# A change to a kernel

A Trainium2 kernel in raw Bass. Each change is traced through the code before it is run; then its result is given, and at the end why.

## The inputs

From the reference program:

~~~python
kernel_name = 'mk_gnn_ffn_d4_gnn_r16_95bd05'
~~~

The reference program's inputs, by name, type and shape:

~~~text
x: float32 [3125, 256]
src: int32 [50000]
dst: int32 [50000]
edge_attr_256: float32 [50000, 256]
L0_gnn_W_lin: float32 [256, 256]
L0_gnn_b_lin: float32 [256]
L0_gnn_W_gat: float32 [256, 256]
L0_gnn_attn_l: float32 [8, 32]
L0_gnn_attn_r: float32 [8, 32]
L0_gnn_gat_bias: float32 [256]
L0_ffn_router_w: float32 [32, 256]
L0_ffn_router_b: float32 [32]
L0_ffn_W1: float32 [32, 256, 64]
L0_ffn_b1: float32 [32, 64]
L0_ffn_W2: float32 [32, 64, 256]
L0_ffn_b2: float32 [32, 256]
L1_gnn_W1: float32 [256, 256]
L1_gnn_b1: float32 [256]
L1_gnn_W2: float32 [256, 256]
L1_gnn_b2: float32 [256]
L1_gnn_W3: float32 [256, 256]
L1_gnn_b3: float32 [256]
L1_gnn_W4: float32 [8, 256]
L1_gnn_b4: float32 [8]
L1_gnn_W5: float32 [8, 256]
L1_gnn_b5: float32 [8]
L1_ffn_Wr: float32 [256, 8]
L1_ffn_br: float32 [8]
L1_ffn_W1: float32 [8, 256, 512]
L1_ffn_b1: float32 [8, 512]
L1_ffn_W2: float32 [8, 512, 256]
L1_ffn_b2: float32 [8, 256]
L1_ffn_gamma: float32 [256]
L1_ffn_beta: float32 [256]
L2_gnn_W1: float32 [4, 256, 512]
L2_gnn_b1: float32 [4, 512]
L2_gnn_bn1_gamma: float32 [4, 512]
L2_gnn_bn1_beta: float32 [4, 512]
L2_gnn_W2: float32 [4, 512, 256]
L2_gnn_b2: float32 [4, 256]
L2_gnn_bn2_gamma: float32 [4, 256]
L2_gnn_bn2_beta: float32 [4, 256]
L2_ffn_Wg: float32 [256, 8]
L2_ffn_bg: float32 [8]
L2_ffn_bias: float32 [8]
L2_ffn_W1: float32 [8, 256, 512]
L2_ffn_b1: float32 [8, 512]
L2_ffn_W2: float32 [8, 512, 256]
L2_ffn_b2: float32 [8, 256]
L3_gnn_W: float32 [256, 256]
L3_gnn_att_src: float32 [8, 32]
L3_gnn_att_dst: float32 [8, 32]
L3_gnn_bias: float32 [256]
L3_gnn_ln_gamma: float32 [256]
L3_gnn_ln_beta: float32 [256]
L3_ffn_attention_mask: float32 [8, 1, 1, 256]
L3_ffn_wr: float32 [256, 1]
L3_ffn_br: float32 [1]
L3_ffn_w1: float32 [256, 1024]
L3_ffn_b1: float32 [1024]
L3_ffn_w2: float32 [1024, 256]
L3_ffn_b2: float32 [256]
~~~

## The kernel

This version passes the check below. Parts that the changes do not touch are left out, as marked.

~~~python
from contextlib import ExitStack, contextmanager
import numpy as np
import concourse.bass as bass
from concourse import mybir
F32 = mybir.dt.float32
I32 = mybir.dt.int32
U32 = mybir.dt.uint32
BF16 = mybir.dt.bfloat16
U16 = mybir.dt.uint16
ALU = mybir.AluOpType
ACT = mybir.ActivationFunctionType
AX = mybir.AxisListType
ENGINE = mybir.EngineType
N, E, D = 3125, 50000, 256
P = 125
T = N // P
EP = 128
CS = -(-E // EP)
# ... lines 19 to 21 left out
QUAD = 4
RING = 64
LOOPS = CS // RING
S = -(-(CS + T - 1) // QUAD) * QUAD
TAIL = S - LOOPS * RING
BANKS = 8
RUNS = 16
RC = -(-CS // RUNS)
C = RUNS * RC
RUN = RC * EP
EPAD = C * EP
NOWHERE = 8192
BLOCKS = 8
BC = RUN // BLOCKS
PAIR = 2 * P
TH = -(-T // 2)
EH = TH * H
WINDOW = 2 * 128 - H
EDGE_COLS = 512
GRP = 5
BODY_TILES = 3
SEAT_BODIES = 19
SEAT_TILES = SEAT_BODIES * BODY_TILES
# ... lines 45 to 54 stand in the diff
class Tools:
    def __init__(self, steps, loads=()):
        self.steps, self.loads = steps, loads
class Steps:
    def __init__(self, eng, sem):
        self.eng, self.sem, self.n, self.i, self.per = eng, sem, 0, None, 0
    def mark(self, ins):
        ins.then_inc(self.sem, 1)
        self.n += 1
        return self.n
# ... lines 65 to 67 left out
    def wait(self, n=None):
        self.eng.wait_ge(self.sem, self.value(n))
    def then(self, ins):
        self.mark(ins)
        self.wait()
    @contextmanager
    def loop(self, count, per):
        start = self.n
        with self.eng.Fori(0, count) as i:
            self.i, self.per = i, per
            yield i
            assert self.n - start == per, (self.n - start, per)
        self.i, self.n = None, start + count * per
def at(i, n):
    return bass.ds(i * n, n)
class Stage:
# ... lines 84 to 91 left out
    def sb(self, name, shape, dt=F32):
        return self.ctx.enter_context(self.nc.sbuf_tensor(f"{self.name}_{name}", shape, dt))
    def ps(self, name, shape, dt=F32):
        return self.ctx.enter_context(self.nc.psum_tensor(f"{self.name}_{name}", shape, dt))
    def sem(self, name):
        number = self.g.first_sem + len(self.taken)
        self.taken.append(number)
        return self.ctx.enter_context(self.nc.semaphore(f"{self.name}_{name}", number))
    def sems(self, name, n):
        return [self.sem(f"{name}{i}") for i in range(n)]
    def gathers(self, n, count, first=0):
        numbers = range(first, first + n)
        got = [self.g.gather_sems[i] for i in numbers], [self.g.gathered[i] for i in numbers]
        for k, i in enumerate(numbers):
            self.g.gathered[i] += 16 * (count[k] if isinstance(count, list) else count)
        return got
    def dram(self, name, shape, dt=F32):
        return self.nc.dram_tensor(f"{self.name}_{name}", shape, dt, kind="Internal").ap()
    def block(self):
        return self.nc.Block()
def for_quads(eng, quad):
    with eng.Fori(0, LOOPS) as i:
        for j in range(0, RING, QUAD):
            quad(i * RING, j)
    for j in range(0, TAIL, QUAD):
        quad(LOOPS * RING, j)
# ... lines 118 to 128 left out
def a_body_ahead(eng, ahead, behind):
    last = T // GRP - 1
# ... lines 131 to 138 left out
def in_turns(eng, *stages):
    last = T // GRP - 1
# ... lines 141 to 161 left out
def load_steps(nc, eng, table, s, n, most):
    return nc.values_load_multi_w_load_instructions(table[0:1, bass.ds(s, n)], engines=(eng,), min_val=0, max_val=most,
                                                    skip_runtime_bounds_check_because="the tables are clamped where they are made")[1]
def row(ap):
    return ap.rearrange("(a n) -> a n", a=1)
# ... lines 167 to 172 left out
def spread(ap, p=P):
    n = ap.shape[0]
    return bass.AP(ap.tensor, ap.offset, [[0, p], [1, n]])
def prepare(nc, g, A):
    with Stage(nc, g, "prep") as st:
        PS = S // 4
        thr = st.sb("thr", [T, 1])
        first_i = st.sb("first_i", [1, CS], I32)
        first = st.sb("first", [1, CS])
        ones = st.sb("ones", [T, 128])
        past = st.sb("past", [T, CS])
        kio = st.sb("kio", [128, CS])
        begin = st.sb("begin", [128, CS])
        sio = st.sb("sio", [PS, 4])
        junk = st.sb("junk", [128, CS])
# ... lines 188 to 194 stand in the diff
        dst_f = st.sb("dst_f", [PS, 4, EP])
        win_i = st.sb("win_i", [128, RUN + 2], I32)
        win = st.sb("win", [128, RUN + 2])
        last_i = st.sb("last_i", [P, C], I32)
        last = st.sb("last", [P, C])
        node = st.sb("node", [P, T])
        chunk_f = st.sb("chunk_f", [P, T])
        chunk_i = st.sb("chunk_i", [P, T], I32)
        chunk_dst = st.sb("chunk_dst", [P, T, EP], I32)
# ... lines 204 to 206 left out
        zeros = st.sb("zeros", [EP, C * H])
        zero_tiles = C * H // D
        b1 = st.ps("b1", [T, CS])
        b2 = st.ps("b2", [128, CS])
        tp = [st.ps(f"tp{j}", [128, 128]) for j in range(2)]
        pid, window, head, head_f, pid_f, src_i, src_f, high, both, w1, w4 = prep_lookup(nc, g, st, A)
# ... lines 213 to 215 left out
        k_dram = st.dram("k", (PS, 4), I32)
        t_dram = st.dram("t", (PS, 4), I32)
        x_in, small_in, win_in, rows_in = st.sem("x_in"), st.sem("small_in"), st.sem("win_in"), st.gathers(4, 1)[0]
        tabs_out, tabs_in, made = st.sem("tabs_out"), st.sem("tabs_in"), st.sem("made")
        spread_first, summed, dv, steps_known = st.sem("spread_first"), st.sem("summed"), st.sem("dv"), st.sem("steps_known")
        node_in, node_set, chunks_known, last_in, zeroed = st.gathers(GRP, T // GRP, 8)[0], st.sem("node_set"), st.sem("chunks_known"), st.sem("last_in"), st.sem("zeroed")
        first_ready, past_ready, rows_ready, turned, wset = st.sem("first_ready"), st.sem("past_ready"), st.sem("rows_ready"), st.sem("turned"), st.sem("wset")
        with st.block() as block:
            @block.sync
            def _(sp):
                sp.dma_start(first_i[:], row(A["dst_by_place"][0, 0:CS])).then_inc(small_in, 16)
                sp.dma_start(g.ident[:], A["ident"]).then_inc(small_in, 16)
                sp.dma_start(g.src_e[:], A["src_by_place"].bitcast(U32)).then_inc(small_in, 16)
                sp.dma_start(last_i[:], spread(A["dst_by_place"][EP - 1, :])).then_inc(last_in, 16)
                sp.dma_start(src_i[:], A["src"].rearrange("(q c) -> q c", c=BC)).then_inc(pair_in, 16)
# ... lines 231 to 233 left out
                sp.dma_start(g.first_rows[0:EPAD, :].rearrange("(p c) h -> p (c h)", p=EP), zeros[:]).then_inc(zeroed, 16)
                seat_tiles = g.seats.rearrange("(s p) d -> p s d", p=P)
                for s in range(0, SEAT_TILES, zero_tiles):
                    n = min(zero_tiles, SEAT_TILES - s)
                    sp.dma_start(seat_tiles[:, s:s + n, :], zeros[0:P, 0:n * D].rearrange("p (s d) -> p s d", d=D)).then_inc(zeroed, 16)
# ... lines 239 to 243 left out
                for r in range(RUNS):
                    lo, n, off = r * RUN - 1, RUN + 2, 0
                    if r == 0:
                        lo, n, off = 0, n - 1, 1
# ... lines 248 to 264 left out
            def _(pool):
                pool.iota(node[:], pattern=[[P, T]], base=0, channel_multiplier=1,
                          allow_small_or_imprecise_dtypes=True).then_inc(node_set, 1)
                pool.iota(thr[:], pattern=[[0, 1]], base=P, channel_multiplier=P,
                          allow_small_or_imprecise_dtypes=True).then_inc(made, 1)
# ... lines 270 to 400 left out
        dv, var_ready, sd_ready = st.sem("dv"), st.sem("var_ready"), st.sem("sd_ready")
# ... lines 402 to 422 left out
            def _(act):
                act.wait_ge(var_ready, 1)
                act.activation(sd[:], var[:], ACT.Sqrt, bias=eps[:]).then_inc(sd_ready, 1)
def sum_rows(nc, g, name, table, acc):
    with Stage(nc, g, name) as st:
        rows = st.sb("rows", [EP, RING, D])
        hot, part = hots(nc, g, st)
        landed, hot_ready, summed, added = (st.sem(n) for n in ("landed", "hot_ready", "summed", "added"))
        rows_in, before = ring_gathers(st)
        with st.block() as block:
            @block.gpsimd
            def _(pool):
                gather_chunks(pool, g, table, rows, rows_in, summed)
            @block.sync
            def _(sp):
                def quad(s, j):
                    if chunks_in(s, j):
                        wait_for_rows(sp, rows_in, before, s, j)
                        sp.sem_inc(landed, chunks_in(s, j))
                for_quads(sp, quad)
            @block.vector
            def _(v):
                v.sem_inc(added, BANKS)
                for_quads_ahead(v, lambda s, j: make_hot(v, g, hot, s, j, hot_ready),
                                lambda s, j: add_parts(nc, v, g, acc, part, D, s, j, summed, added))
            @block.tensor
            def _(pe):
                multiply_steps(nc, pe, g, hot, part, rows, D, hot_ready, added, landed, summed)
# ... lines 451 to 455 left out
        adj = st0.dram("adj", (T, 128, T * P))
# ... lines 457 to 475 left out
                def _(sp):
                    load_layer(sp, A, 0, w1, w2, cols, w_in)
                    for q in range(UNITS_HELD):
                        load_adjacency(sp, g, adj, ring, 0, 0, q)
                    sp.wait_ge(w_in, 48)
# ... lines 481 to 491 left out
W = 3 * P
# ... lines 493 to 497 left out
    last = T // GRP - 1
# ... lines 499 to 534 left out
        turn = st.sb("turn", [128, 2, KD, W])
# ... lines 536 to 540 left out
        summed, turn_ready, z_done, z_out = (st.sem(n) for n in ("summed", "turn_ready", "z_done", "z_out"))
        stats, dv, var_ready, sd_ready, used, w_in = (st.sem(n) for n in ("stats", "dv", "var_ready", "sd_ready", "used", "w_in"))
# ... lines 543 to 623 left out
        stats, dv, var_ready, sd_ready = (st.sem(n) for n in ("stats", "dv", "var_ready", "sd_ready"))
# ... lines 625 to 664 left out
        tp = [st.ps(f"tp{j}", [P, 512]) for j in range(GRP)]
        hid_ready, turned, put = (st.sem(n) for n in ("hid_ready", "turned", "put"))
# ... lines 667 to 703 left out
        pool.indirect_dma_start(out=g.first_rows, out_offset=bass.IndirectOffsetOnAxis(ap=g.first_row[:, t:t + 1], axis=0),
                                in_=values[:, t, :], in_offset=None).then_inc(done, 16)
# ... lines 706 to 712 left out
            firsts_in, block_ready, turned, put, gated = (st.sem(n) for n in ("firsts_in", "block_ready", "turned", "put", "gated"))
# ... lines 714 to 716 left out
                def _(sp):
                    sp.dma_start(firsts[:], g.first_rows[0:EPAD, :].rearrange("(p c) h -> p c h", p=EP)).then_inc(firsts_in, 16)
# ... lines 719 to 749 left out
        hot_ready, looked_up, picked, added, put, mixed, extra_in = (
            st.sem(n) for n in ("hot_ready", "looked_up", "picked", "added", "put", "mixed", "extra_in"))
        places_in = st.sems("places_in", LOADS)
        ring.rows_in, ring.before = ring_gathers(st)
# ... lines 754 to 766 left out
            def _(pool):
                if extra is not None:
                    pool.wait_ge(extra_in, 16)
                    pool.tensor_tensor(logit[:], logit[:], more[:], ALU.add).then_inc(mixed, 1)
                gather_first(pool, g, table, ring)
# ... lines 772 to 827 left out
    inner, outer, empty = (ALU.add, ALU.max, -BIG) if op == "max" else (ALU.mult, ALU.add, 0.0)
    with Stage(nc, g, name) as st:
        gates = st.sb("gates", [128, 2])
        rows = st.sb("rows", [1, 4, 128])
        carry = st.sb("carry", [1, 2, 128])
        col = st.sb("col", [128, 2])
        rp = st.ps("rp", [1, 512])
        cp = st.ps("cp", [128, 512])
        dv, ends, turned, carried, spread_out = (st.sem(n) for n in ("dv", "ends", "turned", "carried", "spread_out"))
        first = st.sb("first", [128, RUN]) if out_b is None else None
# ... lines 838 to 892 left out
                dv, before_exp, exps = st.sem("dv"), st.sem("before_exp"), st.sem("exps")
                with st.block() as block:
                    @block.vector
                    def _(v):
                        q = Steps(v, dv)
                        body(v, q)
                        v.sem_inc(before_exp, 1)
                    if tag == "exp":
                        @block.scalar
                        def _(act):
                            act.wait_ge(before_exp, 1)
                            act.activation(logit[:], logit[:], ACT.Exp).then_inc(exps, 1)
# ... lines 905 to 931 left out
            turned, put, dv = st.sem("turned"), st.sem("put"), st.sem("dv")
# ... lines 933 to 936 left out
                def _(pe):
                    for m, (x, n, c) in enumerate(blocks):
                        if m >= 4:
                            pe.wait_ge(put, m - 3)
                        pe.transpose(tp[m % 4][:, 0:128], x[:, c * EP:(c + 1) * EP], g.ident[:]).then_inc(turned, 1)
# ... lines 942 to 951 left out
def sum_heads(nc, g, name, table, ring, weight, acc, edge=None):
    WH = weight.shape[2]
    PARTS_HELD = BANKS // 2 if edge is not None else BANKS
    SLOTS, LAST = 4, RUN - LOOPS * EDGE_COLS
    QUADS = RING // QUAD
    with Stage(nc, g, name) as st:
        rows, rows_in, before = ring.rows, ring.rows_in, ring.before
        hot = st.sb("hot", [EP, BANKS, P])
        part = [st.ps(f"part{j}", [P, 512]) for j in range(PARTS_HELD)]
        hot_ready, weight_ready, msg_ready, summed, added = (
            st.sem(n) for n in ("hot_ready", "weight_ready", "msg_ready", "summed", "added"))
        cleared = st.sem("cleared")
# ... lines 964 to 966 left out
            own = st.ps("own", [128, 512])
# ... lines 968 to 990 left out
            def _(pool):
                gather_chunks(pool, g, table, rows, rows_in, summed, RING)
# ... lines 993 to 1058 left out
        tp = [st.ps(f"tp{j}", [128, 512]) for j in range(2)]
# ... lines 1060 to 1065 left out
        kept = st.sem("kept")
        (sent,), (before,) = st.gathers(1, T)
# ... lines 1068 to 1085 left out
            def _(pool):
                to_first_edges(pool, g, ends_ready, 2, ends[:, :, H:], sent)
# ... lines 1088 to 1179 left out
            ends = st.sb("ends", [P, T, 2 * H])
# ... lines 1181 to 1196 left out
                def _(sp):
                    sp.dma_start(bias[:], spread(A["L0_gnn_gat_bias"])).then_inc(b_in, 16)
# ... lines 1199 to 1215 left out
        ends = st0.sb("ends", [P, T, 2 * H])
# ... lines 1217 to 1232 left out
            own, most, edge_scale, own_scale, den = (st.sb(n, [P, T, H]) for n in ("own", "most", "edge_scale", "own_scale", "den"))
# ... lines 1234 to 1238 left out
                def _(sp):
                    sp.dma_start(bias[:], spread(A["L3_gnn_bias"])).then_inc(b_in, 16)
                    for t in range(0, T, GRP):
                        sp.dma_start(feat[:, t:t + GRP, :], table.rearrange("(t p) d -> p t d", p=P)[:, t:t + GRP, :]).then_inc(feat_in, 16)
                @block.scalar
                def _(act):
                    act.wait_ge(before_exp, 1)
                    act.activation(edge_scale[:], edge_scale[:], ACT.Exp).then_inc(exps, 1)
                    act.activation(own_scale[:], own_scale[:], ACT.Exp).then_inc(exps, 1)
# ... lines 1248 to 1278 left out
        c_in, dv = st.sem("c_in"), st.sem("dv")
        with st.block() as block:
            @block.sync
            def _(sp):
                sp.dma_start(gb[:, 0, :], spread(gamma)).then_inc(c_in, 16)
                sp.dma_start(gb[:, 1, :], spread(beta)).then_inc(c_in, 16)
# ... lines 1285 to 1300 left out
        rows, rows_in, before = ring.rows, ring.rows_in, ring.before
        own = st.sb("own", [EP, RING // 2, D])
        hot, part = hots(nc, g, st)
        hot_ready, mixed, msg_ready, summed, added = (st.sem(n) for n in ("hot_ready", "mixed", "msg_ready", "summed", "added"))
        own_in = st.sems("own_in", RING // 2 // QUAD)
        cleared = st.sem("cleared")
# ... lines 1307 to 1320 left out
            def _(pool):
                gather_chunks(pool, g, table, rows, rows_in, summed, RING)
            @block.sync
            def _(sp):
                for c in range(0, CS, QUAD):
                    n = min(QUAD, CS - c)
                    if c >= OWN:
                        sp.wait_ge(mixed, c + n - OWN)
                    sp.dma_start(own[:, c % OWN:c % OWN + n, :], feats_v[:, c:c + n, :]).then_inc(own_in[c % OWN // QUAD], 16)
# ... lines 1330 to 1366 left out
            ends = st1.sb("ends", [P, T, 2 * H])
# ... lines 1368 to 1381 left out
        b1 = st.sb("b1", [128, KD])
# ... lines 1383 to 1387 left out
        rows = st.sb("rows", [P, T, D])
        pp = [st.ps(f"pp{k}", [128, 512]) for k in range(KD)]
        bp = st.ps("bp", [1, 512])
        tp = [st.ps(f"tp{j}", [128, 512]) for j in range(2)]
        ep = [st.ps(f"ep{j}", [P, 512]) for j in range(2)]
        ends_kept = st.sem("ends_kept")
        w_in, made, proj_done, proj_ready, dv, normed, x_turned, x_t_ready, kept, e_done, e_out, out = (
            st.sem(n) for n in ("w_in", "made", "proj_done", "proj_ready", "dv", "normed", "x_turned", "x_t_ready", "kept", "e_done", "e_out", "out"))
        (sent,), (before,) = st.gathers(1, T)
# ... lines 1397 to 1413 left out
            def _(pool):
                to_first_edges(pool, g, e_out, 1, ends[:, :, H:], sent)
# ... lines 1416 to 1484 left out
        tp = [st.ps(f"tp{j}", [128, 512]) for j in range(2)]
        sp_ = [st.ps(f"sp{j}", [P, 512]) for j in range(2)]
        ap_ = [st.ps(f"ap{j}", [P, 512]) for j in range(2)]
        w_in, normed, turned, x_t_ready, done, taken, own_put, alone_put, bent, x_added, dv = (
            st.sem(n) for n in ("w_in", "normed", "turned", "x_t_ready", "done", "taken", "own_put", "alone_put", "bent", "x_added", "dv"))
# ... lines 1490 to 1492 left out
            def _(sp):
                sp.dma_start(w23[:, :, 0:D], A["L1_gnn_W2_t"].rearrange("(k p) n -> p k n", p=128)).then_inc(w_in, 16)
                sp.dma_start(w23[:, :, D:], A["L1_gnn_W3_t"].rearrange("(k p) n -> p k n", p=128)).then_inc(w_in, 16)
                sp.dma_start(w1[:], A["L1_gnn_W1_t"].rearrange("(k p) n -> p k n", p=128)).then_inc(w_in, 16)
                for n, v in enumerate((A["L1_gnn_b2"], A["L1_gnn_b3"], A["L1_gnn_b1"])):
                    sp.dma_start(b[:, n, :], spread(v)).then_inc(w_in, 16)
# ... lines 1499 to 1564 left out
def nodes_turned(nc, g, name, x_t, heads, head_out, width, bias=None):
# ... lines 1566 to 1569 left out
        part = st.sb("part", [128, GRP, KD, P])
        tp = [st.ps(f"tp{j}", [128, 512]) for j in range(2)]
        hp = [st.ps(f"hp{j}", [P, 512]) for j in range(2)]
        w_in, normed, turned, part_ready, kept, done, out = (
            st.sem(n) for n in ("w_in", "normed", "turned", "part_ready", "kept", "done", "out"))
        with st.block() as block:
            @block.sync
            def _(sp):
                if heads is not None:
                    sp.dma_start(w[:], heads).then_inc(w_in, 16)
                    sp.dma_start(b[:], spread(bias)).then_inc(w_in, 16)
# ... lines 1581 to 1633 left out
        hid_done, hid_ready, taken, put, dv = (st.sem(n) for n in ("hid_done", "hid_ready", "taken", "put", "dv"))
# ... lines 1635 to 1691 left out
        turn = st.sb("turn", [128, GRP, KD, P])
        tp = [st.ps(f"tp{j}", [128, 512]) for j in range(3)]
        hp = [st.ps(f"hp{j}", [P, 512]) for j in range(3)]
        w_in, normed, turned, turn_ready, kept, done, out = (
            st.sem(n) for n in ("w_in", "normed", "turned", "turn_ready", "kept", "done", "out"))
# ... lines 1697 to 1756 left out
        place = st.sb("place", [P, GRP, 2])
        den = st.sb("den", [P, T])
        dv, waited, gap_ready, exp_ready = (st.sem(n) for n in ("dv", "waited", "gap_ready", "exp_ready"))
# ... lines 1760 to 1793 left out
                def _(act):
                    act.wait_ge(gap_ready, 1)
                    act.activation(share[:, :, 1], share[:, :, 1], ACT.Exp).then_inc(exp_ready, 1)
def seats(nc, g, name, mask, seat, expert_of, experts, top):
    TE = T * experts
    with Stage(nc, g, name) as st:
        both = st.sb("both", [P, TE])
        pid = st.sb("pid", [P, 1])
        before = st.sb("before", [P, P])
        ones = st.sb("ones", [P, P])
# ... lines 1804 to 1810 left out
        ends = st.sb("ends", [P, experts])
# ... lines 1812 to 1815 left out
        passed = st.sb("passed", [1, SEAT_BODIES * 4, experts])
# ... lines 1817 to 1823 left out
            def _(pool):
                pool.iota(pid[:], pattern=[[0, 1]], base=0, channel_multiplier=1, allow_small_or_imprecise_dtypes=True).then_inc(made, 1)
                pool.iota(starts[:], pattern=[[P, T]], base=0, channel_multiplier=0, allow_small_or_imprecise_dtypes=True).then_inc(made, 1)
                pool.iota(number[:], pattern=[[BODY_TILES, SEAT_BODIES], [1, 4]], base=0, channel_multiplier=0,
                          allow_small_or_imprecise_dtypes=True).then_inc(made, 1)
                pool.memset(ones[:], 1.0).then_inc(made, 1)
# ... lines 1830 to 1906 left out
                    def _(pool):
                        for n in range(top):
                            for t in range(T):
                                pool.indirect_dma_start(out=g.seats, out_offset=bass.IndirectOffsetOnAxis(ap=seat[:, n, t:t + 1], axis=0),
                                                        in_=rows[:, t, :], in_offset=None).then_inc(sent, 16)
                    @block.sync
                    def _(sp):
                        sp.wait_ge(g.weights_in, g.weights_due)
                        sp.wait_ge(sent, before + 16 * top * T)
        expert_tiles(nc, g, f"{name}_ffn", expert_of, w1s, b1s, w2s, b2s, results, experts, hidden, HM, FB)
        seats_back(nc, g, f"{name}_back", seat, share, results, top, relu)
def expert_tiles(nc, g, name, expert_of, w1s, b1s, w2s, b2s, results, experts, hidden, HM, FB):
    BT = BODY_TILES
# ... lines 1920 to 2011 left out
def seats_back(nc, g, name, seat, share, results, top, relu):
    PLACES = 8
# ... lines 2014 to 2043 left out
def moe_all(nc, g, A):
    EX, F = A["L1_ffn_W1"].shape[0], A["L1_ffn_W1"].shape[2]
# ... lines 2046 to 2097 left out
                def _(act):
                    for n, x in enumerate((p, r, share)):
                        act.wait_ge(exp_in, n + 1)
                        act.activation(x[:], x[:], ACT.Exp).then_inc(exp_out, 1)
# ... lines 2102 to 2216 left out
                def _(pool):
                    pool.iota(pid[:], pattern=[[0, 1]], base=0, channel_multiplier=1, allow_small_or_imprecise_dtypes=True).then_inc(made, 1)
                @block.tensor
                def _(pe):
                    pe.transpose(rp[:, 0:P], weight[:, :, 0], g.ident[0:P, 0:P]).then_inc(turned, 1)
# ... lines 2222 to 2274 left out
def gather_chunks(pool, g, table, rows, rows_in, summed, first=0):
    for c in range(first, CS):
        if c >= RING and c % QUAD == 0:
            pool.wait_ge(summed, min(c + QUAD - 1, CS - 1) - RING + T)
        pool.indirect_dma_start(out=rows[:, c % RING, 0:D], out_offset=None, in_=table,
                                in_offset=bass.IndirectOffsetOnAxis(ap=g.src_e[:, c:c + 1], axis=0),
# ... lines 2281 to 2286 left out
def make_hot(v, g, hot, s, j, hot_ready):
    k = j % BANKS
    v.tensor_tensor(hot[:, k:k + QUAD, :], g.iota[0:EP, 0:P].unsqueeze(1).to_broadcast([EP, QUAD, P]),
                    g.place_s[:, bass.ds(s + j, QUAD)].unsqueeze(2).to_broadcast([EP, QUAD, P]), ALU.is_equal).then_inc(hot_ready, QUAD)
def add_parts(nc, v, g, acc, part, width, s, j, summed, added):
    held = len(part)
    accf = acc[:].rearrange("p t w -> p (t w)")
    for k, t in enumerate(load_steps(nc, ENGINE.DVE, g.tile_of, s + j, QUAD, T - 1), j):
        v.wait_ge(summed, s + (k + 1))
        v.wait_ge(added, s + (k + held))
        tile = accf[:, at(t, width)]
        v.tensor_tensor(tile, tile, part[k % held][:, 0:width], ALU.add).then_inc(added, 1)
def multiply_steps(nc, pe, g, hot, part, rows, width, hot_ready, added, ready, summed, then=None):
    def quad(s, j):
        for k, slot in enumerate(load_steps(nc, ENGINE.PE, g.slot_of, s + j, QUAD, RING - 1), j):
            pe.wait_ge(hot_ready, s + (k + 1))
            pe.wait_ge(added, s + (k + 1))
            pe.wait_ge(ready, chunks_by(s, k))
            pe.matmul(part[k % len(part)][:, 0:width], hot[:, k % BANKS, :], rows[:, bass.ds(slot, 1), 0:width].rearrange("p a d -> p (a d)"),
                      start=True, stop=True).then_inc(summed, 1)
# ... lines 2307 to 2309 left out
def prep_lookup(nc, g, st, A):
    pid = st.sb("pid", [128, 1], I32)
    window = st.sb("window", [128, WINDOW])
    head = st.sb("head", [128, 1], I32)
    head_f = st.sb("head_f", [128, 1])
    pid_f = st.sb("pid_f", [128, 1])
    src_i = st.sb("src_i", [BLOCKS * RUNS, BC], I32)
    src_f = st.sb("src_f", [BLOCKS * RUNS, BC])
# ... lines 2318 to 2321 left out
    return pid, window, head, head_f, pid_f, src_i, src_f, high, both, w1, w4
def keep_source_ends(v, ready, count, ends, el, kept):
    v.wait_ge(ready, count)
    by_tile = el[:].rearrange("p k (t h) -> p k t h", h=H)
    v.memset(by_tile[:, 1, T // 2:, :], 0.0).then_inc(kept, 1)
    v.tensor_copy(by_tile[:, 0, :, :], ends[:, 0:T:2, 0:H]).then_inc(kept, 1)
    v.tensor_copy(by_tile[:, 1, 0:T // 2, :], ends[:, 1:T:2, 0:H]).then_inc(kept, 1)
    v.wait_ge(kept, 3)
class Ring:
    def __init__(self, nc, g, st, name, width):
        self.rows = st.sb(f"{name}_rows", [EP, RING, width])
        self.rows_in = self.before = None
def gather_first(pool, g, table, ring):
    for c in range(RING):
        pool.indirect_dma_start(out=ring.rows[:, c, 0:D], out_offset=None, in_=table,
                                in_offset=bass.IndirectOffsetOnAxis(ap=g.src_e[:, c:c + 1], axis=0),
# ... lines 2338 to 2509 stand in the diff
    t0, n = PARTS[h]
    tiles = adj.rearrange("t p c -> p t c")[:, bass.ds(i * GRP + t0, n), q * (UNIT * P):(q + 1) * (UNIT * P)]
    sp.dma_start(ring[:, q, 0:n, :], tiles).then_inc(g.adj_in[q], 16)
def load_layer(sp, A, layer, w1, w2, cols, w_in):
    sp.dma_start(w1[:, layer % 2, :, :], A["L2_gnn_W1"][layer].rearrange("(k p) n -> p k n", p=128)).then_inc(w_in, 16)
    sp.dma_start(w2[:, layer % 2, :, :], A["L2_gnn_W2"][layer].rearrange("(f p) n -> p f n", p=128)).then_inc(w_in, 16)
    sp.dma_start(cols[:, layer % 2, :, :], A["L2_gnn_cols"][layer]).then_inc(w_in, 16)
def build(nc, A, out, layers):
    with ExitStack() as ctx:
# ... lines 2519 to 2525 left out
        def sb(name, shape, dt=F32):
            return ctx.enter_context(nc.sbuf_tensor(name, shape, dt))
        g.x = sb("x", [P, T, D])
        g.ident = sb("ident", [128, 128])
        g.iota = sb("iota", [128, 128])
        g.ones = sb("ones", [128, 1])
        g.src_e = sb("src_e", [EP, C], U32)
# ... lines 2533 to 2539 stand in the diff
        g.first_row = sb("first_row", [P, T], U32)
        g.low_of = sb("low_of", [128, 2])
        g.high_of = sb("high_of", [128, 1])
        g.of_head = sb("of_head", [128, WINDOW])
        g.edge_proj = sb("edge_proj", [128, KD, WINDOW])
        g.lookup = nc.dram_tensor("lookup", (BLOCKS * RUNS, 2, BC), BF16, kind="Internal").ap()
        g.edge_own = nc.dram_tensor("edge_own", (128, RUN), F32, kind="Internal").ap()
        g.first_rows = nc.dram_tensor("first_rows", (EPAD + N, H), F32, kind="Internal").ap()
# ... lines 2548 to 2557 left out
                def _(sp):
                    out_tiles = out.rearrange("(t p) d -> p t d", p=P)
                    for t in range(0, T, GRP):
                        sp.dma_start(out_tiles[:, t:t + GRP, :], g.x[:, t:t + GRP, :]).then_inc(stored, 16)
                    sp.wait_ge(stored, 16 * (T // GRP))
LAYERS = (gat, moe_one, edge_gat, moe_all, gin, moe_two, gat_loops, ffn_top)
def laid_out(inputs):
# ... lines 2565 to 2567 left out
    def take(names):
        return [cols(a.pop(n)) for n in names]
# ... lines 2570 to 2598 left out
~~~

## The check

Each version is built for the chip and then run in the instruction-level simulator with its race detector on. The run must end, and the outputs must be finite and agree with the reference within bounds. A version can fail by a data race, a semaphore race, a deadlock, NaN or inf, wrong values, a read of memory that it has not written, or a refusal by the build. The simulator fills memory that was never written with NaN and refuses most reads of bytes that still belong to an earlier tile.

## Change 1, to the kernel above

~~~diff
--- before.py
+++ after.py
@@ -45,10 +45,16 @@
 SEATS = SEAT_TILES * P
 BANK_OF = (0, 1, 0)
 UNIT = 5
+STRIP = 25
+STRIPS = N // STRIP
+STRIP_STEPS = 516
+STRIP_COLS = (T + 1) * STRIP
+STRIP_SLOTS = 8
 UNITS_HELD = T // UNIT
 BIG = 1e30
 EPS = 1e-5
 assert TAIL % QUAD == 0 and RUNS * H == 128 and RC % GRP == 0 and T % GRP == 0
+assert STRIP_STEPS >= CS + STRIPS - 1 and STRIPS <= 128
 assert CS - LOOPS * RING < TAIL and T + 2 * QUAD < RING
 class Core:
     pass
@@ -188,7 +194,7 @@
         cnt = st.sb("cnt", [PS, 4])
         kf = st.sb("kf", [PS, 4])
         tf = st.sb("tf", [PS, 4])
-        ki = g.chunk_of
+        ki = st.sb("ki", [PS, 4], I32)
         ti = st.sb("ti", [PS, 4], I32)
         base = st.sb("base", [PS, 4])
         dst_rows = st.sb("dst_rows", [PS, 4, EP], I32)
@@ -2338,172 +2344,227 @@
                                 ).then_inc(ring.rows_in[c // QUAD], 16)
 def adjacency(nc, g, A, adj):
     with Stage(nc, g, "adj") as st0:
-        lo_s = st0.sb("lo_s", [EP, S])
-        far_s = st0.sb("far_s", [EP, S])
-        numbers = st0.sb("numbers", [EP, T * P + 1], U16)
-        end_of = st0.sb("end_of", [1, T], I32)
-        adjacency_steps(nc, g, A, lo_s, far_s, numbers, end_of)
-        adjacency_counts(nc, g, adj, lo_s, far_s, numbers, end_of)
-def adjacency_steps(nc, g, A, lo_s, far_s, numbers, end_of):
-    PS = S // 4
+        lo_s = st0.sb("lo_s", [EP, STRIP_STEPS])
+        far_s = st0.sb("far_s", [EP, STRIP_STEPS])
+        numbers = st0.sb("numbers", [EP, STRIP_COLS], U16)
+        strip_of = st0.sb("strip_of", [1, STRIP_STEPS], I32)
+        end_of = st0.sb("end_of", [1, STRIPS], I32)
+        adjacency_steps(nc, g, A, lo_s, far_s, numbers, strip_of, end_of)
+        adjacency_counts(nc, g, adj, lo_s, far_s, numbers, strip_of, end_of)
+def adjacency_steps(nc, g, A, lo_s, far_s, numbers, strip_of, end_of):
+    J = 6
+    PS = STRIP_STEPS // J
     with Stage(nc, g, "adj_steps") as st:
-        count = st.sb("count", [EP, T * P + 1])
-        src_rows = st.sb("src_rows", [PS, 4, EP], I32)
-        src_f = st.sb("src_f", [PS, 4, EP])
-        src_s = st.sb("src_s", [EP, S])
-        tile_i = st.sb("tile_i", [EP, S], I32)
-        hi_s = st.sb("hi_s", [EP, S])
-        below = st.sb("below", [EP, S])
-        inside = st.sb("inside", [EP, S])
-        tile_f = st.sb("tile_f", [1, S])
-        passed = st.sb("passed", [1, 4, S])
-        end_f = st.sb("end_f", [1, T])
+        first_i = st.sb("first_i", [1, CS], I32)
+        first = st.sb("first", [1, CS])
+        thr = st.sb("thr", [STRIPS, 1])
+        own = st.sb("own", [STRIPS, 1])
+        ones = st.sb("ones", [STRIPS, 128])
+        past = st.sb("past", [STRIPS, CS])
+        end_f = st.sb("end_f", [STRIPS, 1])
+        kio = st.sb("kio", [PS, CS])
+        sio = st.sb("sio", [PS, J])
+        begin = st.sb("begin", [PS, CS])
+        junk = st.sb("junk", [PS, J, CS])
+        kf = st.sb("kf", [PS, J])
+        tf = st.sb("tf", [PS, J])
+        base = st.sb("base", [PS, J])
+        ki = st.sb("ki", [PS, J], I32)
+        ti = st.sb("ti", [PS, J], I32)
+        count = st.sb("count", [EP, STRIP_COLS])
+        src_rows = st.sb("src_rows", [PS, J, EP], I32)
+        dst_rows = st.sb("dst_rows", [PS, J, EP], I32)
+        src_f = st.sb("src_f", [PS, J, EP])
+        dst_f = st.sb("dst_f", [PS, J, EP])
+        src_s = st.sb("src_s", [EP, STRIP_STEPS])
+        place = st.sb("place", [EP, STRIP_STEPS])
+        tile_i = st.sb("tile_i", [EP, STRIP_STEPS], I32)
+        hi_s = st.sb("hi_s", [EP, STRIP_STEPS])
+        below = st.sb("below", [EP, STRIP_STEPS])
+        inside = st.sb("inside", [EP, STRIP_STEPS])
+        b1 = st.ps("b1", [STRIPS, 512])
+        b2 = st.ps("b2", [128, 512])
+        rp = st.ps("rp", [1, 512])
         tp = [st.ps(f"tp{j}", [EP, 512]) for j in range(4)]
-        counted, rows_ready, turned, put, dv = (st.sem(n) for n in ("counted", "rows_ready", "turned", "put", "dv"))
-        rows_in, before = st.gathers(4, 1)
+        firsts_in, made, first_ready, spread_first, past_ready, summed, end_ready, end_turned = (
+            st.sem(n) for n in ("firsts_in", "made", "first_ready", "spread_first", "past_ready", "summed", "end_ready", "end_turned"))
+        steps_known, tabs_out, tabs_in, rows_ready, turned, put, dv = (
+            st.sem(n) for n in ("steps_known", "tabs_out", "tabs_in", "rows_ready", "turned", "put", "dv"))
+        src_in, src_before = st.gathers(J, 1)
+        dst_in, dst_before = st.gathers(J, 1, J)
+        t_dram = st.dram("t", (PS, J), I32)
         with st.block() as block:
+            @block.sync
+            def _(sp):
+                sp.dma_start(first_i[:], row(A["dst_by_place"][0, 0:CS])).then_inc(firsts_in, 16)
+                sp.wait_ge(steps_known, 1)
+                sp.dma_start(t_dram, ti[:]).then_inc(tabs_out, 16)
+                sp.wait_ge(tabs_out, 16)
+                sp.dma_start(strip_of[:], t_dram.rearrange("(o p) j -> o (p j)", o=1)).then_inc(tabs_in, 16)
+                sp.wait_ge(tabs_in, 16)
             @block.gpsimd
             def _(pool):
-                src_c = A["src"].rearrange("(c p) -> c p", p=EP)
-                for j in range(4):
-                    pool.indirect_dma_start(out=src_rows[:, j, :], out_offset=None, in_=src_c,
-                                            in_offset=bass.IndirectOffsetOnAxis(ap=g.chunk_of[:, j:j + 1].bitcast(U32), axis=0),
-                                            ).then_inc(rows_in[j], 16)
-                pool.iota(count[:], pattern=[[1, T * P + 1]], base=0, channel_multiplier=0,
-                          allow_small_or_imprecise_dtypes=True).then_inc(counted, 1)
+                pool.iota(thr[:], pattern=[[0, 1]], base=STRIP, channel_multiplier=STRIP,
+                          allow_small_or_imprecise_dtypes=True).then_inc(made, 1)
+                pool.iota(own[:], pattern=[[0, 1]], base=0, channel_multiplier=1,
+                          allow_small_or_imprecise_dtypes=True).then_inc(made, 1)
+                pool.memset(ones[:], 1.0).then_inc(made, 1)
+                pool.iota(kio[:], pattern=[[1, CS]], base=0, channel_multiplier=0,
+                          allow_small_or_imprecise_dtypes=True).then_inc(made, 1)
+                pool.iota(sio[:], pattern=[[1, J]], base=0, channel_multiplier=J,
+                          allow_small_or_imprecise_dtypes=True).then_inc(made, 1)
+                pool.iota(count[:], pattern=[[1, STRIP_COLS]], base=0, channel_multiplier=0,
+                          allow_small_or_imprecise_dtypes=True).then_inc(made, 1)
+                pool.wait_ge(steps_known, 1)
+                for rows, ends, arrived in ((dst_rows, A["dst"], dst_in), (src_rows, A["src"], src_in)):
+                    for j in range(J):
+                        pool.indirect_dma_start(out=rows[:, j, :], out_offset=None, in_=ends.rearrange("(c p) -> c p", p=EP),
+                                                in_offset=bass.IndirectOffsetOnAxis(ap=ki[:, j:j + 1].bitcast(U32), axis=0),
+                                                ).then_inc(arrived[j], 16)
             @block.tensor
             def _(pe):
-                for j in range(4):
-                    pe.wait_ge(rows_ready, j + 1)
-                    pe.transpose(tp[j][:, 0:PS], src_f[:, j, :], g.ident[0:PS, 0:PS]).then_inc(turned, 1)
+                pe.wait_ge(made, 6)
+                pe.wait_ge(first_ready, 1)
+                pe.matmul(b1[:, 0:CS], ones[0:1, 0:STRIPS], first[:], start=True, stop=True).then_inc(spread_first, 1)
+                pe.wait_ge(past_ready, 1)
+                pe.matmul(b2[:, 0:CS], ones[:], past[:], start=True, stop=True).then_inc(summed, 1)
+                pe.wait_ge(end_ready, 1)
+                pe.transpose(rp[0:1, 0:STRIPS], end_f[:], g.ident[0:STRIPS, 0:STRIPS]).then_inc(end_turned, 1)
+                for n, rows in enumerate((dst_f, src_f)):
+                    for j in range(J):
+                        pe.wait_ge(rows_ready, n * J + j + 1)
+                        if n * J + j >= 4:
+                            pe.wait_ge(put, n * J + j - 3)
+                        pe.transpose(tp[(n * J + j) % 4][:, 0:PS], rows[:, j, :], g.ident[0:PS, 0:PS]).then_inc(turned, 1)
             @block.vector
             def _(v):
                 q = Steps(v, dv)
-                q.mark(v.tensor_copy(tile_f[:], g.tile_of[:]))
-                q.mark(v.memset(end_f[:], float(S)))
+                v.wait_ge(firsts_in, 16)
+                v.tensor_copy(first[:], first_i[:]).then_inc(first_ready, 1)
+                v.wait_ge(made, 6)
+                q.mark(v.tensor_copy(numbers[:], count[:]))
+                v.wait_ge(spread_first, 1)
+                v.tensor_scalar(past[:], b1[:, 0:CS], thr[:, 0:1], None, ALU.is_ge, ALU.add, accum_out=end_f[:]).then_inc(past_ready, 1)
+                v.wait_ge(past_ready, 1)
+                q.then(v.tensor_scalar(end_f[:], end_f[:], -1.0, float(CS), ALU.mult, ALU.add))
+                q.then(v.tensor_scalar(end_f[:], end_f[:], 1.0, float(STRIP_SLOTS), ALU.max, ALU.add))
+                v.tensor_tensor(end_f[:], end_f[:], own[:], ALU.add).then_inc(end_ready, 1)
+                v.wait_ge(summed, 1)
+                q.then(v.tensor_tensor(begin[:], kio[:], b2[0:PS, 0:CS], ALU.add))
+                for j in range(J):
+                    q.mark(v.tensor_scalar(junk[:, j, :], begin[:], sio[:, j:j + 1], None, ALU.is_le, ALU.add, accum_out=kf[:, j:j + 1]))
                 q.wait()
-                for t in range(T - 1):
-                    if t >= 4:
-                        q.wait(q.n - 3)
-                    q.mark(v.tensor_scalar(passed[:, t % 4, :], tile_f[:], float(t), None, ALU.is_le, ALU.add, accum_out=end_f[:, t:t + 1]))
+                q.then(v.tensor_scalar(kf[:], kf[:], -1.0, 0.0, ALU.add, ALU.max))
+                q.mark(v.tensor_copy(ki[:], kf[:]))
+                q.then(v.tensor_tensor(tf[:], sio[:], kf[:], ALU.subtract))
+                q.mark(v.tensor_scalar(base[:], tf[:], float(STRIP), None, ALU.mult))
+                q.then(v.tensor_scalar(tf[:], tf[:], float(STRIPS - 1), None, ALU.min))
+                v.tensor_copy(ti[:], tf[:]).then_inc(steps_known, 1)
+                v.wait_ge(end_turned, 1)
+                q.mark(v.tensor_copy(end_of[:], rp[0:1, 0:STRIPS]))
                 q.wait()
-                q.mark(v.tensor_copy(end_of[:], end_f[:]))
-                for j in range(4):
-                    v.wait_ge(rows_in[j], before[j] + 16)
+                def keep(n, j, to):
+                    v.wait_ge(turned, n * J + j + 1)
+                    v.tensor_copy(to[:].rearrange("p (s j) -> p s j", j=J)[:, :, j], tp[(n * J + j) % 4][:, 0:PS]).then_inc(put, 1)
+                for j in range(J):
+                    v.wait_ge(dst_in[j], dst_before[j] + 16)
+                    v.tensor_scalar(dst_f[:, j, :], dst_rows[:, j, :], base[:, j:j + 1], None, ALU.subtract).then_inc(rows_ready, 1)
+                    if j >= 1:
+                        keep(0, j - 1, place)
+                for j in range(J):
+                    v.wait_ge(src_in[j], src_before[j] + 16)
                     v.tensor_copy(src_f[:, j, :], src_rows[:, j, :]).then_inc(rows_ready, 1)
-                for j in range(4):
-                    v.wait_ge(turned, j + 1)
-                    v.tensor_copy(src_s[:].rearrange("p (s j) -> p s j", j=4)[:, :, j], tp[j][:, 0:PS]).then_inc(put, 1)
-                v.wait_ge(put, 4)
+                    if j >= 1:
+                        keep(1, j - 1, src_s)
+                    else:
+                        keep(0, J - 1, place)
+                keep(1, J - 1, src_s)
+                v.wait_ge(put, 2 * J)
                 q.then(v.tensor_scalar(tile_i[:], src_s[:], 1.0 / P, None, ALU.mult))
                 q.then(v.tensor_copy(hi_s[:], tile_i[:]))
                 q.then(v.scalar_tensor_tensor(lo_s[:], hi_s[:], -float(P), src_s[:], ALU.mult, ALU.add))
                 q.then(v.tensor_scalar(below[:], lo_s[:], 0.0, None, ALU.is_lt))
                 q.mark(v.tensor_tensor(hi_s[:], hi_s[:], below[:], ALU.subtract))
                 q.mark(v.scalar_tensor_tensor(lo_s[:], below[:], float(P), lo_s[:], ALU.mult, ALU.add))
-                q.then(v.tensor_scalar(inside[:], g.place_s[:], 0.0, None, ALU.is_ge))
-                q.mark(v.scalar_tensor_tensor(inside[:], g.place_s[:], float(P), inside[:], ALU.is_lt, ALU.mult))
-                q.then(v.scalar_tensor_tensor(far_s[:], hi_s[:], float(P), g.place_s[:], ALU.mult, ALU.add))
+                q.then(v.tensor_scalar(inside[:], place[:], 0.0, None, ALU.is_ge))
+                q.mark(v.scalar_tensor_tensor(inside[:], place[:], float(STRIP), inside[:], ALU.is_lt, ALU.mult))
+                q.then(v.scalar_tensor_tensor(far_s[:], hi_s[:], float(STRIP), place[:], ALU.mult, ALU.add))
                 q.then(v.scalar_tensor_tensor(far_s[:], far_s[:], 1.0, inside[:], ALU.add, ALU.mult))
-                q.mark(v.tensor_scalar(far_s[:], far_s[:], -1.0, None, ALU.add))
-                v.wait_ge(counted, 1)
-                q.mark(v.tensor_copy(numbers[:], count[:]))
-                q.wait()
-def adjacency_counts(nc, g, adj, lo_s, far_s, numbers, end_of):
-    SLOTS, SIZE = 8, 500
-    FIRST, COLS = 3, T * P
+                q.then(v.tensor_scalar(far_s[:], far_s[:], -1.0, None, ALU.add))
+def adjacency_counts(nc, g, adj, lo_s, far_s, numbers, strip_of, end_of):
+    SETS, HALF, BODY = 4, STRIP_COLS // 2, 16
+    PER_TILE, ACROSS = P // STRIP, STRIP_COLS // STRIP
     with Stage(nc, g, "adj_counts") as st:
-        low = st.sb("low", [EP, SLOTS, 128], BF16)
-        far = st.sb("far", [EP, SLOTS, COLS + 1], BF16)
+        low = st.sb("low", [EP, STRIP_SLOTS, 128], BF16)
+        far = st.sb("far", [EP, STRIP_SLOTS, STRIP_COLS], BF16)
         none = st.sb("none", [EP, 128 + 512], BF16)
-        tile = st.sb("tile", [128, 2, COLS])
-        zeros = st.sb("zeros", [128, FIRST * SIZE])
-        banks = -(-COLS // SIZE)
-        part = [st.ps(f"part{n}", [128, n * 512]) for n in (FIRST, banks - FIRST)]
-        empty, hot_ready, done_first, done, copied, first_cleared, cleared, mixed = (
-            st.sem(n) for n in ("empty", "hot_ready", "done_first", "done", "copied", "first_cleared", "cleared", "mixed"))
+        tile = st.sb("tile", [128, 2, ACROSS * P])
+        zeros = st.sb("zeros", [128, STRIP_COLS])
+        part = st.ps("part", [128, SETS, 2, 512])
+        empty, hot_ready, done, copied, cleared, mixed = (st.sem(n) for n in ("empty", "hot_ready", "done", "copied", "cleared", "mixed"))
         put = st.sems("put", 2)
-        REST = COLS - (banks - 1) * SIZE
-        pieces = [(0, 0, FIRST, SIZE, 0), (1, 0, banks - 1 - FIRST, SIZE, FIRST * SIZE), (1, banks - 1 - FIRST, 1, REST, (banks - 1) * SIZE)]
-        def in_banks(piece):
-            group, first, count, width, _ = piece
-            return part[group][:].rearrange("p (b c) -> p b c", c=512)[:, first:first + count, 0:width]
+        def for_steps(eng, quad):
+            bodies = STRIP_STEPS // BODY
+            with eng.Fori(0, bodies) as i:
+                for j in range(0, BODY, QUAD):
+                    quad(i * BODY, j)
+            for j in range(0, STRIP_STEPS - bodies * BODY, QUAD):
+                quad(bodies * BODY, j)
         with st.block() as block:
             @block.vector
             def _(v):
                 v.memset(none[:], 0.0).then_inc(empty, 1)
                 v.memset(zeros[:], 0.0).then_inc(empty, 1)
-                v.sem_inc(done, SLOTS)
+                v.sem_inc(done, STRIP_SLOTS)
                 def quad(s, j):
                     v.wait_ge(done, s + (j + QUAD))
                     for k in range(j, j + QUAD):
-                        v.tensor_scalar(low[:, k % SLOTS, :], numbers[:, 0:128], lo_s[:, bass.ds(s + k, 1)], None, ALU.is_equal).then_inc(hot_ready, 1)
-                        v.tensor_scalar(far[:, k % SLOTS, :], numbers[:], far_s[:, bass.ds(s + k, 1)], None, ALU.is_equal).then_inc(hot_ready, 1)
-                for_quads(v, quad)
+                        v.tensor_scalar(low[:, k % STRIP_SLOTS, :], numbers[:, 0:128], lo_s[:, bass.ds(s + k, 1)], None, ALU.is_equal).then_inc(hot_ready, 1)
+                        v.tensor_scalar(far[:, k % STRIP_SLOTS, :], numbers[:], far_s[:, bass.ds(s + k, 1)], None, ALU.is_equal).then_inc(hot_ready, 1)
+                for_steps(v, quad)
             @block.tensor
             def _(pe):
                 pe.wait_ge(empty, 1)
-                for group in part:
-                    for b in range(group.shape[1] // 512):
-                        mm = pe.matmul(group[:, b * 512:(b + 1) * 512], none[:, 0:128], none[:, 128:], start=True, stop=True)
-                mm.then_inc(first_cleared, 1)
-                pe.sem_inc(cleared, 1)
-                def multiply(k, group, b):
-                    lo = (b if group == 0 else FIRST + b) * SIZE
-                    n = min(SIZE, COLS - lo)
-                    return pe.matmul(part[group][:, b * 512:b * 512 + n], low[:, k % SLOTS, :], far[:, k % SLOTS, lo:lo + n],
-                                     start=False, stop=True, skip_group_check=True)
+                for n in range(SETS):
+                    for b in range(2):
+                        mm = pe.matmul(part[:, n, b, :], none[:, 0:128], none[:, 128:], start=True, stop=True)
+                mm.then_inc(cleared, SETS)
                 def quad(s, j):
-                    for k, tile_now in enumerate(load_steps(nc, ENGINE.PE, g.tile_of, s + j, QUAD, T - 1), j):
-                        turn = (tile_now & 31) + 1
+                    for k, strip in enumerate(load_steps(nc, ENGINE.PE, strip_of, s + j, QUAD, STRIPS - 1), j):
+                        kept = strip & (SETS - 1)
                         pe.wait_ge(hot_ready, s * 2 + 2 * (k + 1))
-                        pe.wait_ge(first_cleared, turn)
-                        for b in range(FIRST):
-                            mm = multiply(k, 0, b)
-                        mm.then_inc(done_first, 1)
-                        pe.wait_ge(cleared, turn)
-                        for b in range(banks - FIRST):
-                            mm = multiply(k, 1, b)
+                        pe.wait_ge(cleared, (strip & 127) + 1)
+                        for b in range(2):
+                            mm = pe.matmul(part[:, bass.ds(kept, 1), b, 0:HALF].rearrange("p a c -> p (a c)"), low[:, k % STRIP_SLOTS, :],
+                                           far[:, k % STRIP_SLOTS, b * HALF:(b + 1) * HALF], start=False, stop=True, skip_group_check=True)
                         mm.then_inc(done, 1)
-                for_quads(pe, quad)
+                for_steps(pe, quad)
             @block.scalar
             def _(act):
                 act.wait_ge(empty, 2)
-                def take(t, piece):
-                    group, first, count, width, lo = piece
-                    to = tile[:, t % 2, lo:lo + count * width].rearrange("p (b c) -> p b c", c=width)
-                    act.activation(to, in_banks(piece), ACT.Copy).then_inc(copied, 1)
-                def clear(piece, count_in):
-                    group, first, count, width, lo = piece
-                    nothing = zeros[:, 0:count * width].rearrange("p (b c) -> p b c", c=width)
-                    act.activation(in_banks(piece), nothing, ACT.Copy).then_inc(count_in, 1)
-                for t in range(T):
-                    last = act.value_load(end_of[0:1, t:t + 1], min_val=1, max_val=S) if t < T - 1 else S
-                    if t >= 2:
+                nothing = zeros[:].rearrange("p (b c) -> p b c", b=2)
+                for w in range(STRIPS):
+                    t, n = w // PER_TILE, w % PER_TILE
+                    last = act.value_load(end_of[0:1, w:w + 1], min_val=1, max_val=STRIP_STEPS + STRIP_SLOTS)
+                    if n == 0 and t >= 2:
                         act.wait_ge(put[t % 2], 16 * (t // 2))
-                    act.wait_ge(done_first, last)
-                    take(t, pieces[0])
-                    act.wait_ge(copied, 3 * t + 1)
-                    clear(pieces[0], first_cleared)
-                    act.wait_ge(done, last + SLOTS)
-                    take(t, pieces[1])
-                    take(t, pieces[2])
-                    act.wait_ge(copied, 3 * t + 3)
-                    clear(pieces[1], empty)
-                    clear(pieces[2], empty)
-                    act.wait_ge(empty, 2 * t + 4)
-                    act.sem_inc(cleared, 1)
+                    act.wait_ge(done, last)
+                    held = part[:, w % SETS, :, 0:HALF]
+                    to = tile[:, t % 2, :].rearrange("p (b a c) -> p b a c", b=2, c=P)[:, :, :, n * STRIP:(n + 1) * STRIP]
+                    act.activation(to, held.rearrange("p b (a c) -> p b a c", c=STRIP), ACT.Copy).then_inc(copied, 1)
+                    act.wait_ge(copied, w + 1)
+                    act.activation(held, nothing, ACT.Copy).then_inc(cleared, 1)
             @block.gpsimd
             def _(pool):
                 for t in range(T):
-                    pool.wait_ge(copied, 3 * t + 3)
+                    pool.wait_ge(copied, PER_TILE * (t + 1))
                     own = tile[0:P, t % 2, t * P:(t + 1) * P]
                     pool.tensor_tensor(own, own, g.ident[0:P, 0:P], ALU.add).then_inc(mixed, 1)
             @block.sync
             def _(sp):
                 for t in range(T):
                     sp.wait_ge(mixed, t + 1)
-                    sp.dma_start(adj[t, :, :], tile[:, t % 2, :]).then_inc(put[t % 2], 16)
+                    sp.dma_start(adj[t, :, :], tile[:, t % 2, 0:T * P]).then_inc(put[t % 2], 16)
                 for n in range(2):
                     sp.wait_ge(put[n], 16 * len(range(n, T, 2)))
 def load_adjacency(sp, g, adj, ring, i, h, q):
@@ -2533,7 +2594,6 @@
         g.place_s = sb("place_s", [EP, S])
         g.tile_of = sb("tile_of", [1, S], I32)
         g.slot_of = sb("slot_of", [1, S], I32)
-        g.chunk_of = sb("chunk_of", [S // 4, 4], I32)
         g.border = sb("border", [128, RUN + 1])
         g.has_border = sb("has_border", [128, 1])
         g.has_border_back = sb("has_border_back", [128, 1])
~~~

### Trace

**Step 1, the hunks.**
- Constants: `STRIP`=25, `STRIPS`=125, `STRIP_STEPS`=516, `STRIP_COLS`=650, `STRIP_SLOTS`=8, with one new assert.
- prep: `ki` becomes a local `[PS, 4]` int tile instead of `g.chunk_of`.
- `adjacency`: tiles are resized, and `strip_of` is added.
- `adjacency_steps`: builds its own step tables per strip of 25 destinations. New PSUM tiles are `b1`, `b2` and `rp`, beside `tp`. There are 12 gathers and new semaphores.
- `adjacency_counts`: PSUM becomes four sets of two banks. Steps run by `for_steps`, ACT drains 125 strips, and Pool and SP finish each tile.
- build: `g.chunk_of` is removed.

**Step 2, constants and space.** CS = ceil(50000/128) = 391. The assert needs 516 >= 391 + 124 = 515, which holds with one step spare. PS = 516/6 = 86. PSUM in the steps stage is 1+1+1+4 = 7 banks; in counts `[128, 4, 2, 512]` fp32 is 8 banks, exactly all of them. SBUF in counts falls, because `far` goes from 50016 to 10400 bytes, and that old peak exceeds the grown steps stage. Space closes.

**Step 3, `ki` and `g.chunk_of`.** The printed readers of `g.chunk_of` were prep's alias and the old gathers, and both are replaced. The new `ki` in `adjacency_steps` is written by `v.tensor_copy(ki[:], kf[:])`, and the following `q.then` waits for it before `ti` raises `steps_known`. Pool waits on `steps_known` before gathering. Uses inside omitted lines are not visible.

**Step 4, the table arithmetic.** `thr[w]` = 25(w+1). `past[w,c]` is 1 where first[c] >= 25(w+1), and `b2` sums over w, so begin[c] = c + floor(first[c]/25). At step s, k = count(begin <= s) − 1, clamped at 0, and strip = s − k. For s=0 with an edge in strip 0, k=0 and strip=0. If strip 0 is empty, k is clamped to 0 and strip = s still holds. The last chunk is k=390, since 390·128 = 49920 is below 50000 and its first destination is real. Step 514 gives strip 124. Step 515 gives tf = 125, `base` = 3125, then `ALU.min` with 124 makes `ti` = 124. The offset against 3125 leaves no real destination inside, so `far_s` = −1 there and its product is all zeros. The value is harmless; its memory access is examined in step 8.

**Step 5, order in the steps stage.** Does PE read before data exists? It waits `made` 6 and `first_ready`, then `past_ready`, then `end_ready`. The vector engine raises `end_ready` before waiting on `summed`, so there is no cycle. `tp` has four slots: transpose 4 waits `put` >= 1, transpose 11 waits 8, and `keep` runs one behind `rows_ready`, so both sides advance. The gathers use numbers 0..5 and 6..11, each waited at its own before+16. `base` reads `tf` just before the in-place min writes it. Both are on the in-order vector queue, with no wait between them; a read preceding a later write is likely kept in order here. `strip_of` is waited by SP through `tabs_in`, and `end_of` by `q.wait()`. Those close.

**Step 6, the columns.** `far_s` = hi·25 + place, up to 25·25+24 = 649, within 650. HALF = 325 = 13·25, so each bank holds 13 source tiles. The view `p (b a c)` with b=2, a=13, c=125 puts source tile a at column a·125 + n·25, which matches the old layout hi·125 + place. The store takes `0:T*P`, dropping tile 25. Each of the 3125 stored columns is written by one of five strips before `copied` reaches 5(t+1). Values close.

**Step 7, sets and bits.** Eight `start=True` matmuls write zeros over whole banks and set every column's bit. Later `start=False` matmuls add. ACT's zero copy leaves the bits set, per the Trainium skill's PSUM page, so accumulation restarts from 0. `cleared` is 4 after start; strip 4 waits 5, meaning strip 0 was cleared. A middle strip 60 waits 61 = 4 + 57, which is strips 0..56 cleared, and strip 56 used the same set 0. Strip 124 waits 125 = 4 + 121, so strip 120 was cleared. Reuse of a set is ordered from ACT to PE.

**Step 8, from PE to ACT.** Does `act.wait_ge(done, last)` cover every matmul of strip w? `end_f` = m + 8 + w, where m is the number of chunks with first < 25(w+1), at least 1. The last true step of strip w is (m−1)+w, so m+w steps are finished at `done` = m+w+8, because `v.sem_inc(done, STRIP_SLOTS)` gave 8. For w=0 with m=3: steps 0..2 are done at 11, correct. Step 3 then goes to strip 1, another set.

For w=124: m=391, so `last` = 391+124+8 = 523. That is reached when step 514 completes. But `for_steps` runs 32 bodies of 16 plus `quad(512, 0)`, so PE also runs step 515. Its strip is 124 (step 4), hence `kept` = 124 & 3 = 0, the same two banks. Its waits are `hot_ready` >= 1032, satisfied by the vector engine regardless of ACT, and `cleared` >= 125, satisfied since strip 120. Neither waits for ACT's work on strip 124.

Meanwhile ACT, released at 523, reads `part[:, 0, :, 0:HALF]` with the Copy and then writes zeros to it. Nothing orders that read or that write against step 515's two matmuls. `done` would need to reach 524 for ordering. The removed code had just that case: `if t < T - 1 else S` made the last tile wait for all steps, padding included. The new `value_load` applies to every w, and its `max_val` of 524 is only a bound.

**Step 9, does anything else separate them?** Pool and SP come after ACT. PE has no later wait. With vector work per quad signalled per operand, step 515 follows step 514 immediately or after its last two vector compares; ACT's read and clear of 650 columns overlap that window. The PSUM page states that a TensorE write and a ScalarE read of one bank and quadrant at once is a collision.

**Step 10, remaining places.** `put[t % 2]` waits 16·(t//2) before tile reuse: t=2 waits 16, t=24 waits 192. Pool's identity add waits `copied` 125 at the end. `low` and `far` slots reuse after `done` >= s+j+4, which is eight steps back. These close.

**Step 11, weighing.** The tables, layout and bank rotation hold. One fault remains, the padding step 515 adding to strip 124's banks while ACT, released one step early, reads and clears them. The amounts added are zero, so values alone might survive, but the accesses are unordered on every schedule. The forecast is a data race in PSUM.

Verdict before the run: it fails with a data race (chance of passing: 12 in 100).

### Result

The version failed with a data race.

~~~text
PsumBankConflict: PSUM bank conflict (core 0): Activation READ(adj_counts_part) and the earlier PE WRITE(adj_counts_part) both use PSUM bank 0, partitions 0-31, and nothing orders them: the earlier instruction is PE instruction #4347 and engine Activation is only synchronized with PE instructions through #4346.
Prior Instruction I-21346 :  PE Matmult out=[dt.float32@adj_counts_part_set:R[PE_tmp_21344][[4096, 128], [1, 325]]] in=[dt.bfloat16@adj_counts_far_set+1950:[[5200, 128], [1, 325]], dt.bfloat16@adj_counts_low_set+384:[[1024, 128], [1, 128]]] start_tensor_calc=False stop_tensor_calc=True tile_size=(128, 128) tile_position=(0, 0) 
Current Instruction I-23002 : ACT Activation wait:S[adj_counts_done]>=R[Activation_tmp_load_adj_end_of_22992] out=[dt.float32@adj_counts_tile_set+100:[[6500, 128], [125, 26], [1, 25]]] in=[dt.float32@adj_counts_part_set:[[4096, 128], [512, 2], [1, 325]], 0, 1, 0] func=ActivationFunctionType.Copy  update:S[adj_counts_copied]++1
~~~

## Trying a fix

Step 8 found it: PE #4347 reads `far` at 1950 and `low` at 384, slot 3, so it is step 515's first matmul. ACT's read into tile offset 100 is strip 124, released at 523, covering only #4346. Its wait must reach 524, padding included.

~~~diff
--- before.py
+++ after.py
@@ -2546,5 +2546,6 @@
                 for w in range(STRIPS):
                     t, n = w // PER_TILE, w % PER_TILE
-                    last = act.value_load(end_of[0:1, w:w + 1], min_val=1, max_val=STRIP_STEPS + STRIP_SLOTS)
+                    end = STRIP_STEPS + STRIP_SLOTS
+                    last = act.value_load(end_of[0:1, w:w + 1], min_val=1, max_val=end) if w < STRIPS - 1 else end
                     if n == 0 and t >= 2:
                         act.wait_ge(put[t % 2], 16 * (t // 2))
~~~

The count of `done` ends at 8 + 516 = 524, and no PE step waits for ACT's work on strip 124, so the new wait is reached without a deadlock and covers both matmuls of step 515. Earlier strips keep their exact ends, since padding only reaches strip 124. No memory or semaphore is added. What remains is a fault in the later readers of `adj` or in omitted lines, which the first run never reached. Chance of passing: 88 in 100.

The patched version passed the check.

The pass confirms that the wait at 524 orders ACT's last read and clear after step 515; the patched version was not run on a chip. It cures the fault: earlier strips still load their ends from `end_of`, and the change is kept. It gives up only the overlap of step 515 with ACT's work on strip 124. Raising the last strip's end by one in the table that `end_of` holds would be another place; it was not run.

## Why change 1 failed

The rule that decides the case is that two engines' accesses to one PSUM bank and quadrant need an order between them, whatever values they carry. It comes from the message and the PSUM page of the Trainium skill. Before the change, `if t < T - 1 else S` held ACT's work on each group of the last tile's banks until every step's matmuls into that group were done. By that page a TensorE write with a ScalarE read on one bank and quadrant at once raises `PSUM_COLLISION`, so on a chip ACT's read can return wrong data, although the products are zero; this was not run on a chip.

The trace in hindsight. The forecast was right, by the right cause. Step 8 decided it, and step 4 had set up the clamp of 125 to 124. Step 9's overlap window is an estimate; the result shows the missing order, not the timing. Step 3 left omitted uses of `g.chunk_of` unseen; the build went through, which settles that doubt. Step 6 puts the top of `far_s` too high: a real edge has hi at most 24, so its `far_s` is at most 24·25 + 24 = 624; the conclusion that it fits in 650 columns holds. No second fault was named, and the patched version passed without showing one.

To carry over. When a loop is padded past its real steps and the padding index is clamped onto the last group, recount whether the last group's consumer waits for the padding steps too, since even zero contributions still touch its PSUM banks.
